# A change to a kernel

A Trainium2 kernel in raw Bass. Each change is traced through the code before it is run; then its result is given, and at the end why.

## The inputs

From the reference program:

~~~python
kernel_name = 'mk_adaln_ffn_d1_seqx_r4_637a3e'
_drawn_inputs = setup_inputs
def setup_inputs(seed: int=0):
    np.random.seed(seed)
    _w = jnp.asarray
    def _rec_inputs():
        import jax
        import jax.numpy as jnp
        _rk = jax.random.key(seed)
        x = -0.000125 + 0.9999 * jax.random.normal(jax.random.fold_in(_rk, 1), (32, 64, 256), jnp.float32)
        _lenS = 64 - jax.random.randint(jax.random.fold_in(_rk, 7), (32,), 0, max(1, 64 // 4) + 1, jnp.int32)
        _lenS2 = 64 - jax.random.randint(jax.random.fold_in(_rk, 8), (32,), 0, max(1, 64 // 4) + 1, jnp.int32)
        cond_1024 = jax.random.uniform(jax.random.fold_in(_rk, 11), (32, 256), jnp.float32, 0.0, 0.999927)
        return (x, cond_1024)
    x, cond_1024 = _rec_inputs()
    def _L0_cond_setup():
        import jax, jax.numpy as jnp
        import numpy as np
        DT = 0.001
        key = jax.random.key(seed)
        k1, k2 = jax.random.split(key)
        inputs = jax.random.normal(k1, (16, 512, 256), dtype=jnp.float32)
        initial_state = jax.random.uniform(k2, (16, 256), dtype=jnp.float32)
        return {'inputs': inputs, 'initial_state': initial_state}
    _L0_cond_all = _L0_cond_setup()
    _L0_cond_in = {k: v for k, v in _L0_cond_all.items() if k in ()}
    del _L0_cond_all
    def _L0_ffn_setup():
        import jax, jax.numpy as jnp
        import numpy as np
        HID, FFN, E, K = (256, 1024, 8, 2)
        CAP_FACTOR = 1.25
        key = jax.random.key(seed)
        k1, k2, k3, k4 = jax.random.split(key, 4)
        B, T = (4, 512)
        x = jax.random.normal(k1, (B, T, HID), dtype=jnp.float32)
        router_w = jax.random.normal(k2, (E, HID), dtype=jnp.float32) * 0.02
        w1 = jax.random.normal(k3, (E, HID, FFN), dtype=jnp.float32) * 0.02
        w2 = jax.random.normal(k4, (E, FFN, HID), dtype=jnp.float32) * 0.02
        return {'x': x, 'router_w': router_w, 'w1': w1, 'w2': w2}
    _L0_ffn_all = _L0_ffn_setup()
    _L0_ffn_in = {k: v for k, v in _L0_ffn_all.items() if k in ('router_w', 'w1', 'w2')}
    del _L0_ffn_all
    return {'x': x, 'cond_1024': cond_1024, 'L0_ffn_router_w': _L0_ffn_in['router_w'], 'L0_ffn_w1': _L0_ffn_in['w1'], 'L0_ffn_w2': _L0_ffn_in['w2']}
def setup_inputs(seed=0):
    import zlib
    import numpy as np
    out = dict(_drawn_inputs(seed))
    spreads = {}
    factors = {}
    for name, (base, spread) in spreads.items():
        noise = np.random.default_rng([zlib.crc32(name.encode()), seed]).standard_normal(out[name].shape)
        drawn = base * np.exp(spread * noise) if base else spread * noise
        out[name] = jnp.asarray(drawn.astype(out[name].dtype))
    for name, factor in factors.items():
        out[name] = (out[name] * factor).astype(out[name].dtype)
    return out
~~~

## The kernel

This version passes the check below. Parts that the changes do not touch are left out, as marked.

~~~python
from contextlib import ExitStack
import concourse.bass as bass
import numpy as np
from concourse import mybir
F32 = mybir.dt.float32
F32R = mybir.dt.float32r
BF16 = mybir.dt.bfloat16
I32 = mybir.dt.int32
U32 = mybir.dt.uint32
ALU = mybir.AluOpType
ACT = mybir.ActivationFunctionType
AX_X = mybir.AxisListType.X
AX_XY = mybir.AxisListType.XY
P = 128
DT = np.float32(0.001)
SPIKE = float(np.float32(1.0) / DT)
TOP_K = 2
CAP_FACTOR = 1.25
HALF_ULP = 2.0 ** -25
RUN_MAX = 0.49
FAR = 4096.0
def adaln_ffn_kernel(nc, x, cond, router_w, w1, w2, out):
    B, T, H = x.shape
    E, _, FFN = w1.shape
    N = B * T
    TILES = N // P
    BPT = P // T
    KC = H // P
    FC = FFN // P
    CAP = max(1, int(CAP_FACTOR * N / E * TOP_K))
    ST = 2
    SLOTS = ST * P
    PAIRS = P
    EVENTS = P
    JM = 8
    D = E // 2
    INFO = PAIRS + JM + 2
    X_MAX = RUN_MAX / (T * float(DT)) - 0.05
    XG = TILES // 2
    GW = 2 * H
    x_tiles = x.rearrange("(j h) t c -> (h t) j c", h=BPT)
    out_tiles = out.rearrange("(j h) t c -> (h t) j c", h=BPT)
    out_rows = out.rearrange("b t c -> (b t) c")
    w1_rows = w1.rearrange("e h f -> (e h) f")
    with ExitStack() as ctx:
        def sb(name, shape, dt=F32):
            return ctx.enter_context(nc.sbuf_tensor(name, shape, dt))
        def psum(name, shape, dt=F32):
            return ctx.enter_context(nc.psum_tensor(name, shape, dt))
        def sem(name):
            return ctx.enter_context(nc.semaphore(name))
# ... lines 52 to 58 left out
        slot1 = sb("slot1", [P, SLOTS], BF16)
        place = sb("place", [P, EVENTS], BF16)
# ... lines 61 to 64 left out
        first_two = sb("first_two", [P, TOP_K * E])
        desc = sb("desc", [P, E])
        carry = sb("carry", [P, TILES])
        cond3 = sb("cond3", [3 * B, H])
        theta = sb("theta", [3 * B, H])
        theta_r = sb("theta_r", [3 * B, H])
# ... lines 71 to 73 left out
        in_range = sb("in_range", [3 * B, H])
# ... lines 75 to 80 left out
        x_sb = sb("x_sb", [P, TILES, H])
        RING = 4
        rate = sb("rate", [P, RING, 2, H])
        theta_tok = sb("theta_tok", [P, TILES, H])
        XW = H + 4
        floors = sb("floors", [P, RING, 2, H], BF16)
        spikes = sb("spikes", [P, TILES, XW], BF16)
        x_top = sb("x_top", [P, XG])
        count = sb("count", [P, TILES])
        active = sb("active", [P, TILES], BF16)
        before = sb("before", [P, TILES + 1])
        rank_t = sb("rank_t", [P, TILES])
        slot_of = sb("slot_of", [P, TILES])
        to_slot = sb("to_slot", [P, TILES, SLOTS], BF16)
        spikesT = sb("spikesT", [P, KC, SLOTS], BF16)
        slot_info = sb("slot_info", [P, ST, 3])
        chan = sb("chan", [P, ST, JM])
# ... lines 98 to 105 left out
        token_no = sb("token_no", [P, ST])
        inactive = sb("inactive", [P, ST])
        unused = sb("unused", [P, ST])
        base = sb("base", [P, ST, TOP_K * E])
        rank_s = sb("rank_s", [P, ST, TOP_K * E])
        kept = sb("kept", [P, ST, TOP_K * E])
        routed = sb("routed", [P, ST, 2 * E], BF16)
        pair_at = sb("pair_at", [P, ST, E])
        places = sb("places", [P, ST, 2 * E])
# ... lines 115 to 123 left out
        PI = 4
        pair_info = sb("pair_info", [P, ST, PI, E], BF16)
        slot_map = sb("slot_map", [P, ST, E, INFO], BF16)
        from_start = sb("from_start", [P, ST, E, EVENTS], BF16)
        from_end = sb("from_end", [P, ST, E, EVENTS], BF16)
# ... lines 129 to 137 left out
        WR = 4
        w2_sb = sb("w2_sb", [P, WR, FC, H])
        w2_hi = sb("w2_hi", [P, 3, FC, H], F32R)
        w2_lo = sb("w2_lo", [P, 2, FC, H], F32R)
# ... lines 142 to 151 left out
        ffn_out = floors[:, 0:2, :, :].rearrange("p a b c -> p (a b c)").bitcast(F32).rearrange(
            "p (t c) -> p t c", t=ST)
        out_index = sb("out_index", [P, ST], I32)
        NV = 8 + 1 + ST + 1 + 2 * ST * E
        faults = sb("faults", [P, NV])
        fine = sb("fine", [P, NV])
        fine_sum = sb("fine_sum", [P, 1])
# ... lines 159 to 181 left out
        GQ = 4
        NQ = TILES // GQ
        V = 28
# ... lines 185 to 194 left out
        masks = sem("masks")
# ... lines 196 to 201 left out
        vec = sem("vec")
# ... lines 203 to 205 left out
        router_t = sem("router_t")
        router_out = sem("router_out")
        rates = sem("rates")
        counted = sem("counted")
        cums = sem("cums")
        floored = sem("floored")
        diffs = sem("diffs")
        spikes_out = sem("spikes_out")
        act_set = sem("act_set")
        info_set = sem("info_set")
        prefixed = sem("prefixed")
        slotted = sem("slotted")
        compactT = sem("compactT")
        spikesT_out = sem("spikesT_out")
        informed = sem("informed")
        keyed_mm = sem("keyed_mm")
        logits = sem("logits")
        shift_set = sem("shift_set")
# ... lines 224 to 233 left out
        w2_hi_set = sem("w2_hi_set")
        w2_lo_set = sem("w2_lo_set")
# ... lines 236 to 270 left out
        CUM = [bank[i] for i in range(3)]
        DIF = [bank[3 + i] for i in range(3)]
        TH = [bank[6 + i] for i in range(2)]
        within_ps = bank[7][:, 32:32 + TILES]
        total_ps_s = bank[7][:, 64:64 + TILES]
        slotsT_ps = [bank[k][:, 0:SLOTS] for k in range(KC)]
        info_ps = bank[6][:, 32:32 + ST * 3].rearrange("p (t i) -> p t i", t=ST)
        keyed_ps = [bank[2 + t][:, 0:H] for t in range(ST)]
        logit_s = bank[4][:, 0:ST * E].rearrange("p (t e) -> p t e", t=ST)
        rank_ps_s = bank[5][:, 0:ST * 2 * E].rearrange("p (t e) -> p t e", t=ST)
        place_ps = bank[4][:, 64:64 + ST * 2 * E].rearrange("p (t e) -> p t e", t=ST)
        pair_ps = bank[0][:, 32:32 + PI * E].rearrange("p (e i) -> p e i", e=E)
        verdict_ps = bank[6][0:1, 0:1]
        MAP = [bank[i][:, 0:INFO] for i in (0, 1, 6, 7)]
        OUT = [bank[t][:, 0:H] for t in range(ST)]
        HID = [[bank[2], bank[3]], [bank[4], bank[5]]]
        Y = [bank[6][:, 0:H], bank[7][:, 0:H]]
        CH = FC // 2
# ... lines 289 to 296 left out
        def _(sp):
            sp.dma_start(cond3[:, :], cond.unsqueeze(0).to_broadcast([3, B, H])).then_inc(small_in, 16)
            for g in range(XG):
                sp.dma_start(x_sb[:, 2 * g:2 * g + 2, :], x_tiles[:, 2 * g:2 * g + 2, :]).then_inc(x_in[g], 16)
            for e in range(E):
                if e >= WR:
                    sp.wait_ge(w2_lo_set, e - WR + 1)
                sp.dma_start(w2_sb[:, e % WR, :, :], w2[e].rearrange("(f p) c -> p f c", p=P)).then_inc(w2_in[e], 16)
                if e == 1:
                    for g in range(XG):
                        sp.wait_ge(x_in[g], 16)
                    sp.dma_start(out_tiles, x_sb[:, :, :]).then_inc(copied, 16)
            sp.wait_ge(copied, 16)
            sp.wait_ge(added, 16 * ST)
            sp.wait_ge(verdict_set, 1)
            with sp.If(sp.value_load(verdict[0:1, 0:1]) != P * NV):
                with sp.Fori(0, TILES) as j:
                    sp.wait_ge(g_rates, j + 1)
                    sp.dma_start(g_x[:, :], x_tiles[:, bass.ds(j, 1), :].rearrange("p a c -> p (a c)")).then_inc(gx_in, 16)
                with sp.Fori(0, E // 2) as pair:
                    for side in range(2):
                        e = pair * 2 + side
                        sp.wait_ge(y_mm, pair * (2 * NQ) + 1)
                        sp.dma_start(g_w1[:, side, :, :], w1[bass.ds(e, 1), :, :].rearrange("e (k p) f -> p (e k) f", p=P)).then_inc(w_in[side], 16)
                        sp.dma_start(g_w2[:, side, :, :], w2[bass.ds(e, 1), :, :].rearrange("e (k p) c -> p (e k) c", p=P)).then_inc(w_in[side], 16)
                sp.wait_ge(y_add, E * NQ * GQ + 1)
                sp.dma_start(out_tiles, g_acc[:, :, :]).then_inc(out_done, 16)
                sp.wait_ge(out_done, 16)
        @block.gpsimd
        def _(pool):
# ... lines 327 to 351 left out
            def numbers(out, pattern, base=0, step=0):
                return g.iota(out, pattern, base=base, channel_multiplier=step,
                              allow_small_or_imprecise_dtypes=True)
            g.memset(ones_b[:, :], 1.0).then_inc(masks, 1)
            g.memset(zeros_b[:, :], 0.0).then_inc(masks, 1)
            numbers(slot1[:, :], [[1, SLOTS]], 1).then_inc(slot1_set, 1)
            numbers(spikes[:, :, H], [[0, TILES]], step=1).then_inc(masks, 1)
            numbers(spikes[:, :, H + 1], [[1, TILES]]).then_inc(masks, 1)
            g.memset(carry[:, :], 1.0).then_inc(masks, 1)
            g.memset(before[:, 0:1], 0.0).then_inc(masks, 1)
            numbers(place[:, :], [[1, EVENTS]]).then_inc(masks, 1)
            numbers(eight[:, :], [[1, JM]]).then_inc(masks, 1)
            numbers(part[:, :], [[0, 1]], step=1).then_inc(masks, 1)
            numbers(slot_no[:, :], [[P, ST]], step=1).then_inc(masks, 1)
            numbers(desc[:, :], [[-1, E]], E).then_inc(masks, 1)
            g.memset(first_two[:, :], 0.0).then_inc(consts, 1)
            g.memset(faults[:, XG:XG + 1], 0.0).then_inc(masks, 1)
            for e in range(E):
                g.memset(slot_map[:, :, e, INFO - 1:INFO], float(e % 2)).then_inc(masks, 1)
            pool.wait_ge(consts, 10)
            g.memset(first_two[:, 0:1], 1.0).then_inc(masks, 1)
            g.memset(first_two[:, E + 1:E + 2], 1.0).then_inc(masks, 1)
            pool.wait_ge(slot1_set, 1)
            for k in range(KC):
                g.affine_select(out=key_diag[:, k, :], in_=slot1[:, k * P:(k + 1) * P], compare_op=ALU.is_equal,
                                fill=0.0, base=0, pattern=[[-1, P]], channel_multiplier=1).then_inc(masks, 1)
            for d in range(D):
                g.memset(w1_got[:, d, :], 0.0).then_inc(cleared, 1)
            pool.wait_ge(cleared, D)
            for d in range(D):
                pool.wait_ge(indexed, d + 1)
                g.indirect_dma_start(
                    out=w1_got[:, d, :], out_offset=None, in_=w1_rows[:, :],
                    in_offset=bass.IndirectOffsetOnAxis(ap=w1_index[:, d:d + 1], axis=0),
                    bounds_check=E * H - 1, oob_is_err=False, compute_op=ALU.bypass).then_inc(w1_in[d], 16)
            pool.wait_ge(copied, 16)
            for t in range(ST):
                pool.wait_ge(out_set, t + 1)
                g.indirect_dma_start(
                    out=out_rows[:, :], out_offset=bass.IndirectOffsetOnAxis(ap=out_index[:, t:t + 1], axis=0),
                    in_=ffn_out[:, t, :], in_offset=None, bounds_check=N - 1, oob_is_err=False,
                    compute_op=ALU.add).then_inc(added, 16)
            pool.wait_ge(added, 16 * ST)
        MASKS = 30
        @block.tensor
        def _(pe):
            def spread_theta(g):
                if g >= 2:
                    pe.wait_ge(theta_out, g - 1)
                for i in range(2):
                    j = 2 * g + i
                    mm = nc.tensor.matmul(TH[g % 2][:, i * H:(i + 1) * H],
                                          spread[:, BPT * j:BPT * (j + 1), :].rearrange("k b t -> k (b t)"),
                                          theta3[:, :], start=True, stop=True)
                mm.then_inc(thetas, 1)
            def cumulate(g):
                pe.wait_ge(rates, g + 1)
                if g >= 3:
                    pe.wait_ge(floored, g - 2)
                nc.tensor.matmul(CUM[g % 3][:, 0:GW], cum_seq[:, :],
                                 rate[:, g % RING, :, :].rearrange("p j c -> p (j c)"),
                                 start=True, stop=True).then_inc(cums, 1)
            def difference(g):
                pe.wait_ge(floored, g + 1)
                if g >= 3:
                    pe.wait_ge(counted, 2 * (g - 2))
                nc.tensor.matmul(DIF[g % 3][:, 0:GW], step_seq[:, :],
                                 floors[:, g % RING, :, :].rearrange("p j c -> p (j c)"),
                                 start=True, stop=True).then_inc(diffs, 1)
# ... lines 421 to 436 left out
            pe.wait_ge(act_set, 1)
            pe.wait_ge(masks, MASKS)
            nc.tensor.matmul(within_ps, cum_tile[:, :], active[:, :], start=True, stop=True)
            nc.tensor.matmul(total_ps_s, ones_b[:, :], active[:, :], start=True, stop=True).then_inc(prefixed, 1)
            pe.wait_ge(info_set, 1)
            for j in range(TILES):
                pe.wait_ge(slotted, j + 1)
                for k in range(KC):
                    mm = nc.tensor.matmul(slotsT_ps[k], spikes[:, j, k * P:(k + 1) * P], to_slot[:, j, :],
                                          start=(j == 0), stop=(j == TILES - 1))
            mm.then_inc(compactT, 1)
            pe.wait_ge(router_out, 1)
            for t in range(ST):
                for j in range(TILES):
                    mm = nc.tensor.matmul(info_ps[:, t, :], to_slot[:, j, t * P:(t + 1) * P], spikes[:, j, H:H + 3],
                                          start=(j == 0), stop=(j == TILES - 1))
            mm.then_inc(informed, 1)
            pe.wait_ge(spikesT_out, KC)
            for t in range(ST):
                for i, k in ((i, k) for i in range(3) for k in range(KC)):
                    mm = nc.tensor.matmul(logit_s[:, t, :], spikesT[:, k, t * P:(t + 1) * P], router3[:, i, k, :],
# ... lines 458 to 464 left out
            def count_slots(dst, src):
                for t in range(ST):
                    mm = nc.tensor.matmul(dst[:, t, :], cum_tile[:, :], src[:, t, :], start=True, stop=(t == 0))
                    for before_t in range(t):
                        mm = nc.tensor.matmul(dst[:, t, :], ones_b[:, :], src[:, before_t, :],
                                              start=False, stop=(before_t == t - 1))
                return mm
# ... lines 472 to 482 left out
            mm.then_inc(placed, 1)
            def make_map(d):
                pe.wait_ge(maps_set, d + 1)
                n = 0
                for e in (2 * d, 2 * d + 1):
                    for edge in (from_start, from_end):
                        for t in range(ST):
                            mm = nc.tensor.matmul(MAP[d], edge[:, t, e, :], slot_map[:, t, e, :],
                                                  start=(n == 0), stop=(n == 4 * ST - 1))
                            n += 1
                mm.then_inc(mapped, 1)
            def take_pairs():
                pe.wait_ge(info_set2, 1)
                for e in range(E):
                    for t in range(ST):
                        mm = nc.tensor.matmul(pair_ps[:, e, :], slot_map[:, t, e, 0:PAIRS], pair_info[:, t, :, e],
                                              start=(t == 0), stop=(t == ST - 1))
                mm.then_inc(pair_mm, 1)
            def hidden(d):
                pe.wait_ge(w1_in[d], 16)
                pe.wait_ge(map_out, d + 1)
                for half in range(2):
                    if d >= 2:
                        pe.wait_ge(h_done, 4 * (d - 2) + 2 * half + 2)
                    for i in range(CH):
                        f = half * CH + i
                        mm = nc.tensor.matmul(HID[d % 2][half][:, i * PAIRS:(i + 1) * PAIRS],
                                              w1_got[:, d, f * P:(f + 1) * P], ev_pair[:, d, :], start=True, stop=True)
                    mm.then_inc(h_ready, 1)
# ... lines 512 to 533 left out
            def combine(d):
                pe.wait_ge(y_set, 2 * d + 2)
                pe.wait_ge(paired, d + 1)
                for t in range(ST):
                    mm = nc.tensor.matmul(OUT[t], to_out[:, d, t * P:(t + 1) * P], y[:, d % 2, :],
                                          start=(d == 0), stop=(d == D - 1))
                    if d == D - 1:
                        mm.then_inc(combined, 1)
# ... lines 542 to 600 left out
        def _(act):
            act.dma_start(router_rows[:, :], router_w).then_inc(few_in, 16)
            def take_theta(g):
                act.wait_ge(thetas, g + 1)
                nc.scalar.copy(theta_tok[:, 2 * g:2 * g + 2, :].rearrange("p j c -> p (j c)"), TH[g % 2][:, 0:GW]).then_inc(theta_out, 1)
            def take_spikes(g):
                act.wait_ge(diffs, g + 1)
                for i in range(2):
                    j = 2 * g + i
                    nc.scalar.activation(spikes[:, j, 0:H], DIF[g % 3][:, i * H:(i + 1) * H], ACT.Copy,
                                         accum_out=count[:, j:j + 1]).then_inc(counted, 1)
# ... lines 612 to 619 left out
            def round_w2(e):
                act.wait_ge(w2_in[e], 16)
                if e >= 3:
                    act.wait_ge(y_ready, e - 2)
                nc.scalar.copy(w2_hi[:, e % 3, :, :], w2_sb[:, e % WR, :, :]).then_inc(w2_hi_set, 1)
            def take_map(d):
                act.wait_ge(info_out, d + 1)
                nc.scalar.copy(ev_pair[:, d, :], MAP[d][:, 0:PAIRS]).then_inc(map_out, 1)
            def gelu(d):
                if d >= 2:
                    act.wait_ge(y_ready, 2 * (d - 1))
                for half in range(2):
                    act.wait_ge(h_ready, 2 * d + half + 1)
                    for dst in (hT_hi, hT):
                        nc.scalar.activation(dst[:, d % 2, half * CH:(half + 1) * CH, :].rearrange("p f n -> p (f n)"),
                                             HID[d % 2][half][:, 0:CH * PAIRS], ACT.Gelu, scale=SPIKE).then_inc(h_done, 1)
            round_w2(0)
            round_w2(1)
            act.wait_ge(compactT, 1)
            for k in range(KC):
                nc.scalar.copy(spikesT[:, k, :], slotsT_ps[k]).then_inc(spikesT_out, 1)
            act.wait_ge(shift_set, 1)
            nc.scalar.activation(expo[:, :, :], shifted[:, :, :], ACT.Exp).then_inc(exps, 1)
            act.wait_ge(warmed, 1)
            nc.scalar.activation(warm[:, 2:3], warm[:, 0:1], ACT.Gelu).then_inc(warmed, 1)
            round_w2(2)
            for d in range(D - 1):
                take_map(d)
            gelu(0)
            take_map(D - 1)
# ... lines 650 to 674 left out
        def _(dve):
            v = nc.vector
            steps = [0]
            def link(ins):
                steps[0] += 1
                ins.then_inc(vec, 1)
                dve.wait_ge(vec, steps[0])
            def loose(ins):
                steps[0] += 1
                ins.then_inc(vec, 1)
# ... lines 685 to 697 left out
            def take_rates(g):
                dve.wait_ge(x_in[g], 16)
                v.tensor_scalar(rate[:, g % RING, :, :], x_sb[:, 2 * g:2 * g + 2, :], 0.0, float(DT),
                                ALU.max, ALU.mult).then_inc(rates, 1)
# ... lines 702 to 720 left out
            dve.wait_ge(counted, TILES)
            v.tensor_scalar(active[:, :], count[:, :], 0.5, None, ALU.is_gt).then_inc(act_set, 1)
            v.tensor_copy(spikes[:, :, H + 2], count[:, :]).then_inc(info_set, 1)
            dve.wait_ge(act_set, 1)
            dve.wait_ge(masks, MASKS)
            dve.wait_ge(prefixed, 1)
            link(v.tensor_tensor_scan(before[:, 1:TILES + 1], carry[:, :], total_ps_s, 0.0, ALU.mult, ALU.add))
            link(v.tensor_tensor(rank_t[:, :], within_ps, before[:, 0:TILES], ALU.add))
            link(v.tensor_tensor(slot_of[:, :], rank_t[:, :], active[:, :], ALU.mult))
            for j in range(TILES):
                v.tensor_scalar(to_slot[:, j, :], slot1[:, :], slot_of[:, j:j + 1], None, ALU.is_equal).then_inc(slotted, 1)
            loose(v.tensor_scalar(unused[:, :], slot_no[:, :], before[:, TILES:TILES + 1], FAR, ALU.is_ge, ALU.mult))
            dve.wait_ge(informed, 1)
            link(v.tensor_copy(slot_info[:, :, :], info_ps))
            link(v.scalar_tensor_tensor(token_no[:, :], slot_info[:, :, 1], float(P), slot_info[:, :, 0], ALU.mult, ALU.add))
            link(v.tensor_tensor(inactive[:, :], token_no[:, :], slot_no[:, :], ALU.subtract))
            for t in range(ST):
                loose(v.tensor_scalar(base[:, t, :], first_two[:, :], inactive[:, t:t + 1], unused[:, t:t + 1], ALU.mult, ALU.add))
            loose(v.tensor_tensor(out_index[:, :], token_no[:, :], unused[:, :], ALU.add))
            dve.wait_ge(logits, 1)
            link(v.tensor_reduce(top_l[:, :], logit_s, AX_X, ALU.max))
            v.tensor_tensor(shifted[:, :, :], logit_s, top_l[:, :].unsqueeze(2).to_broadcast([P, ST, E]),
                            ALU.subtract).then_inc(shift_set, 1)
            dve.wait_ge(exps, 1)
            for t in range(ST):
                loose(v.max(best[:, t, :], expo[:, t, :]))
            dve.wait_ge(vec, steps[0])
            for t in range(ST):
                loose(v.max_index(best_at[:, t, :], best[:, t, :], expo[:, t, :]))
            dve.wait_ge(vec, steps[0])
            for k in range(TOP_K):
                v.tensor_tensor(chosen[:, :, k * E:(k + 1) * E], eight[:, :].unsqueeze(1).to_broadcast([P, ST, E]),
                                best_at[:, :, k].unsqueeze(2).to_broadcast([P, ST, E]), ALU.is_equal).then_inc(chose, 1)
            dve.wait_ge(chose, TOP_K)
            dve.wait_ge(ranked, 1)
            link(v.tensor_tensor(rank_s[:, :, :], rank_ps_s, base[:, :, :], ALU.add))
            link(v.scalar_tensor_tensor(kept[:, :, :], rank_s[:, :, :], float(CAP), chosen[:, :, :], ALU.is_le, ALU.mult))
            link(v.tensor_tensor(routed[:, :, 0:E], kept[:, :, 0:E], kept[:, :, E:2 * E], ALU.add))
            v.tensor_tensor(routed[:, :, E:2 * E], routed[:, :, 0:E],
                            slot_info[:, :, 2].unsqueeze(2).to_broadcast([P, ST, E]), ALU.mult).then_inc(routes, 1)
            dve.wait_ge(keyed_mm, 1)
            for t in range(ST):
                loose(v.max(chan[:, t, :], keyed_ps[t]))
            dve.wait_ge(vec, steps[0])
            for t in range(ST):
                loose(v.tensor_copy(slot_map[:, t, :, PAIRS:PAIRS + JM], chan[:, t, :].unsqueeze(1).to_broadcast([P, E, JM])))
            dve.wait_ge(routes, 1)
            dve.wait_ge(placed, 1)
            loose(v.tensor_tensor(pair_at[:, :, :], place_ps[:, :, 0:E], routed[:, :, 0:E], ALU.mult))
            loose(v.tensor_tensor(ev_start[:, :, :], place_ps[:, :, E:2 * E], routed[:, :, E:2 * E], ALU.subtract))
            loose(v.tensor_copy(places[:, :, :], place_ps))
            dve.wait_ge(vec, steps[0])
            loose(v.tensor_copy(slot_map[:, :, :, PAIRS + JM], ev_start[:, :, :]))
            def make_maps(d):
                for e in (2 * d, 2 * d + 1):
                    for t in range(ST):
                        v.tensor_scalar(from_start[:, t, e, :], place[:, :], ev_start[:, t, e:e + 1], None, ALU.is_ge)
                        v.tensor_scalar(from_end[:, t, e, :], place[:, :], places[:, t, E + e:E + e + 1], -1.0, ALU.is_ge, ALU.mult)
                        ins = v.tensor_scalar(slot_map[:, t, e, 0:PAIRS], slot1[:, 0:PAIRS], pair_at[:, t, e:e + 1], None, ALU.is_equal)
                ins.then_inc(maps_set, 1)
            def make_indices(d):
                one = lambda tile: tile[:, d:d + 1]
                dve.wait_ge(mapped, d + 1)
                v.tensor_copy(ev_info[:, d, :], MAP[d][:, PAIRS:INFO]).then_inc(info_out, 1)
                dve.wait_ge(info_out, d + 1)
                link(v.tensor_scalar(one(nth), ev_info[:, d, JM:JM + 1], -1.0, part[:, 0:1], ALU.mult, ALU.add))
                link(v.scalar_tensor_tensor(nth_chan[:, d, :], eight[:, :], one(nth), ev_info[:, d, 0:JM],
                                            ALU.is_equal, ALU.mult, accum_out=one(ev_chan)))
                loose(v.tensor_scalar(one(ev_far), one(ev_chan), 0.0, FAR, ALU.is_equal, ALU.mult))
                loose(v.scalar_tensor_tensor(one(ev_row), ev_info[:, d, JM + 1:JM + 2], float(H), one(ev_chan),
                                             ALU.mult, ALU.add))
                dve.wait_ge(vec, steps[0])
                v.scalar_tensor_tensor(one(w1_index), one(ev_row), float(2 * d * H - 1), one(ev_far),
                                       ALU.add, ALU.add).then_inc(indexed, 1)
            def split_w2(e):
                dve.wait_ge(w2_hi_set, e + 1)
                if e >= 2:
                    dve.wait_ge(y_ready, e - 1)
                v.tensor_tensor(w2_lo[:, e % 2, :, :], w2_sb[:, e % WR, :, :], w2_hi[:, e % 3, :, :],
                                ALU.subtract).then_inc(w2_lo_set, 1)
            def split_h(d):
                for half in range(2):
                    dve.wait_ge(h_done, 4 * d + 2 * half + 2)
                    at = (slice(None), d % 2, slice(half * CH, (half + 1) * CH), slice(None))
                    v.tensor_tensor(hT_lo[at], hT[at], hT_hi[at], ALU.subtract).then_inc(h_lo_set, 1)
            def take_y(e):
                d = e // 2
                dve.wait_ge(y_ready, e + 1)
                if e % 2 == 0:
                    v.tensor_scalar(y_even[:, d % 2, :], Y[0], pair_gate[:, e:e + 1], None, ALU.mult).then_inc(y_set, 1)
                else:
                    dve.wait_ge(y_set, e)
                    v.scalar_tensor_tensor(y[:, d % 2, :], Y[1], pair_gate[:, e:e + 1], y_even[:, d % 2, :],
                                           ALU.mult, ALU.add).then_inc(y_set, 1)
            def look_at_x(g):
                loose(v.tensor_reduce(x_top[:, g:g + 1], x_sb[:, 2 * g:2 * g + 2, :], AX_XY, ALU.max))
            make_maps(0)
            loose(v.tensor_tensor(top_sum[:, :], best[:, :, 0], best[:, :, 1], ALU.add))
            make_maps(1)
            dve.wait_ge(vec, steps[0])
            loose(v.reciprocal(top_inv[:, :], top_sum[:, :]))
            make_indices(0)
# ... lines 823 to 828 left out
                                      gate[:, :].unsqueeze(2).to_broadcast([P, ST, E]), ALU.mult))
            make_maps(3)
            make_indices(2)
            split_w2(0)
            link(v.tensor_tensor(gates[:, :, :], gates_a[:, :, :], gates_b[:, :, :], ALU.add))
            link(v.tensor_copy(pair_info[:, :, 0, :], gates[:, :, :]))
            link(v.tensor_tensor(gates_r[:, :, :], gates[:, :, :], pair_info[:, :, 0, :], ALU.subtract))
            link(v.tensor_copy(pair_info[:, :, 1, :], gates_r[:, :, :]))
            loose(v.tensor_scalar(pair_info[:, :, 3, :], slot_no[:, :].unsqueeze(2).to_broadcast([P, ST, E]), 1.0, None, ALU.add))
            v.tensor_tensor(pair_info[:, :, 2, :], gates_r[:, :, :], pair_info[:, :, 1, :], ALU.subtract).then_inc(info_set2, 1)
            split_h(0)
            make_indices(3)
# ... lines 841 to 847 left out
            for d in range(D):
                v.tensor_scalar(to_out[:, d, :], slot1[:, :], pair_slot[:, d:d + 1], None, ALU.is_equal).then_inc(paired, 1)
            split_w2(2)
            split_h(1)
            take_y(1)
            split_w2(3)
            look_at_x(0)
            look_at_x(1)
            take_y(2)
            split_w2(4)
            split_h(2)
            take_y(3)
            split_w2(5)
            look_at_x(2)
            look_at_x(3)
            look_at_x(4)
            take_y(4)
            split_w2(6)
            split_h(3)
            take_y(5)
            split_w2(7)
            look_at_x(5)
            look_at_x(6)
            look_at_x(7)
            C = XG
            link(v.tensor_scalar(in_range[:, :], cond3[:, :], 0.0, None, ALU.is_ge))
            link(v.scalar_tensor_tensor(theta_r[:, :], cond3[:, :], 1.0, in_range[:, :], ALU.is_lt, ALU.mult))
            link(v.tensor_reduce(theta[:, 0:1], theta_r[:, :], AX_X, ALU.add))
            loose(v.tensor_scalar(faults[0:3 * B, C:C + 1], theta[:, 0:1], -1.0, float(H), ALU.mult, ALU.add))
            C += 1
            loose(v.tensor_scalar(faults[:, C:C + 1], before[:, TILES:TILES + 1], -float(SLOTS), None, ALU.add))
            C += 1
            link(v.tensor_scalar(chan_hit[:, :, :], chan[:, :, :], 0.0, None, ALU.is_gt))
            link(v.tensor_reduce(hits[:, :], chan_hit[:, :, :], AX_X, ALU.add))
            loose(v.tensor_tensor(faults[:, C:C + ST], hits[:, :], slot_info[:, :, 2], ALU.not_equal))
# ... lines 883 to 885 left out
                                      places[:, :, ends:ends + E], -float(room), None, ALU.add))
                C += ST * E
            assert C == NV
            link(v.tensor_scalar(faults[:, 0:XG], x_top[:, :], -X_MAX, None, ALU.add))
            take_y(6)
            link(v.tensor_scalar(fine[:, :], faults[:, :], 0.0, None, ALU.is_le))
            v.tensor_reduce(fine_sum[:, :], fine[:, :], AX_X, ALU.add).then_inc(summed_up, 1)
            take_y(7)
            dve.wait_ge(verdict_mm, 1)
# ... lines 895 to 903 left out
                def set_up(ins):
                    setup[0] += 1
                    ins.then_inc(turned_out, 1)
                    dve.wait_ge(turned_out, setup[0])
# ... lines 908 to 915 left out
                    def link(ins):
                        done[0] += 1
                        ins.then_inc(g_vec, 1)
                        dve.wait_ge(g_vec, j * V + done[0])
# ... lines 920 to 977 left out
_INS = ["x", "cond_1024", "L0_ffn_router_w", "L0_ffn_w1", "L0_ffn_w2"]
_OUTS = [((32, 64, 256), "float32")]
def kernel(**inputs):
# ... lines 981 to 986 left out
    for name in _INS:
        a = _np.ascontiguousarray(inputs[name])
        arrays[f"in_{name}_dram"] = a
        args.append(nc.dram_tensor(f"in_{name}_dram", a.shape, _mybir.dt.from_np(a.dtype), kind="ExternalInput").ap())
    for i, (shape, dtype) in enumerate(_OUTS):
        dt = _mybir.dt.from_np(_np.dtype(dtype))
        args.append(nc.dram_tensor(f"out_{i}_dram", shape, dt, kind="ExternalOutput").ap())
# ... lines 994 to 997 left out
~~~

## The check

Each version is built for the chip and then run in the instruction-level simulator with its race detector on. The run must end, and the outputs must be finite and agree with the reference within bounds. A version can fail by a data race, a semaphore race, a deadlock, NaN or inf, wrong values, a read of memory that it has not written, or a refusal by the build. The simulator fills memory that was never written with NaN and refuses most reads of bytes that still belong to an earlier tile.

## Change 1, to the kernel above

~~~diff
--- before.py
+++ after.py
@@ -10,7 +10,6 @@
 ALU = mybir.AluOpType
 ACT = mybir.ActivationFunctionType
 AX_X = mybir.AxisListType.X
-AX_XY = mybir.AxisListType.XY
 P = 128
 DT = np.float32(0.001)
 SPIKE = float(np.float32(1.0) / DT)
@@ -36,6 +35,7 @@
     D = E // 2
     INFO = PAIRS + JM + 2
     X_MAX = RUN_MAX / (T * float(DT)) - 0.05
+    POOL_TILES = 3
     XG = TILES // 2
     GW = 2 * H
     x_tiles = x.rearrange("(j h) t c -> (h t) j c", h=BPT)
@@ -85,7 +85,7 @@
         XW = H + 4
         floors = sb("floors", [P, RING, 2, H], BF16)
         spikes = sb("spikes", [P, TILES, XW], BF16)
-        x_top = sb("x_top", [P, XG])
+        x_bound = sb("x_bound", [P, 1])
         count = sb("count", [P, TILES])
         active = sb("active", [P, TILES], BF16)
         before = sb("before", [P, TILES + 1])
@@ -152,7 +152,7 @@
         ffn_out = floors[:, 0:2, :, :].rearrange("p a b c -> p (a b c)").bitcast(F32).rearrange(
             "p (t c) -> p t c", t=ST)
         out_index = sb("out_index", [P, ST], I32)
-        NV = 8 + 1 + ST + 1 + 2 * ST * E
+        NV = 1 + 1 + ST + 1 + 2 * ST * E
         faults = sb("faults", [P, NV])
         fine = sb("fine", [P, NV])
         fine_sum = sb("fine_sum", [P, 1])
@@ -206,6 +206,7 @@
         router_t = sem("router_t")
         router_out = sem("router_out")
         rates = sem("rates")
+        x_seen = sem("x_seen")
         counted = sem("counted")
         cums = sem("cums")
         floored = sem("floored")
@@ -214,9 +215,14 @@
         act_set = sem("act_set")
         info_set = sem("info_set")
         prefixed = sem("prefixed")
+        slots_set = sem("slots_set")
         slotted = sem("slotted")
+        slotted2 = sem("slotted2")
+        pair_at_set = sem("pair_at_set")
+        pairs_mapped = sem("pairs_mapped")
         compactT = sem("compactT")
         spikesT_out = sem("spikesT_out")
+        spikesT_out2 = sem("spikesT_out2")
         informed = sem("informed")
         keyed_mm = sem("keyed_mm")
         logits = sem("logits")
@@ -358,6 +364,7 @@
             numbers(spikes[:, :, H], [[0, TILES]], step=1).then_inc(masks, 1)
             numbers(spikes[:, :, H + 1], [[1, TILES]]).then_inc(masks, 1)
             g.memset(carry[:, :], 1.0).then_inc(masks, 1)
+            g.memset(x_bound[:, :], -X_MAX).then_inc(masks, 1)
             g.memset(before[:, 0:1], 0.0).then_inc(masks, 1)
             numbers(place[:, :], [[1, EVENTS]]).then_inc(masks, 1)
             numbers(eight[:, :], [[1, JM]]).then_inc(masks, 1)
@@ -365,7 +372,7 @@
             numbers(slot_no[:, :], [[P, ST]], step=1).then_inc(masks, 1)
             numbers(desc[:, :], [[-1, E]], E).then_inc(masks, 1)
             g.memset(first_two[:, :], 0.0).then_inc(consts, 1)
-            g.memset(faults[:, XG:XG + 1], 0.0).then_inc(masks, 1)
+            g.memset(faults[:, 1:2], 0.0).then_inc(masks, 1)
             for e in range(E):
                 g.memset(slot_map[:, :, e, INFO - 1:INFO], float(e % 2)).then_inc(masks, 1)
             pool.wait_ge(consts, 10)
@@ -378,12 +385,35 @@
             for d in range(D):
                 g.memset(w1_got[:, d, :], 0.0).then_inc(cleared, 1)
             pool.wait_ge(cleared, D)
-            for d in range(D):
+            pool.wait_ge(slots_set, 1)
+            for j in range(TILES - POOL_TILES, TILES):
+                g.tensor_scalar(to_slot[:, j, :], slot1[:, :], slot_of[:, j:j + 1], None, ALU.is_equal).then_inc(slotted2, 1)
+            def split_w2(e):
+                pool.wait_ge(w2_hi_set, e + 1)
+                g.tensor_tensor(w2_lo[:, e % 2, :, :], w2_sb[:, e % WR, :, :], w2_hi[:, e % 3, :, :],
+                                ALU.subtract).then_inc(w2_lo_set, 1)
+            def map_pairs(d):
+                for e in (2 * d, 2 * d + 1):
+                    for t in range(ST):
+                        ins = g.tensor_scalar(slot_map[:, t, e, 0:PAIRS], slot1[:, 0:PAIRS], pair_at[:, t, e:e + 1],
+                                              None, ALU.is_equal)
+                ins.then_inc(pairs_mapped, 1)
+            def gather(d):
                 pool.wait_ge(indexed, d + 1)
                 g.indirect_dma_start(
                     out=w1_got[:, d, :], out_offset=None, in_=w1_rows[:, :],
                     in_offset=bass.IndirectOffsetOnAxis(ap=w1_index[:, d:d + 1], axis=0),
                     bounds_check=E * H - 1, oob_is_err=False, compute_op=ALU.bypass).then_inc(w1_in[d], 16)
+            split_w2(0)
+            pool.wait_ge(pair_at_set, 1)
+            map_pairs(0)
+            map_pairs(1)
+            gather(0)
+            map_pairs(2)
+            gather(1)
+            map_pairs(3)
+            gather(2)
+            gather(3)
             pool.wait_ge(copied, 16)
             for t in range(ST):
                 pool.wait_ge(out_set, t + 1)
@@ -392,7 +422,7 @@
                     in_=ffn_out[:, t, :], in_offset=None, bounds_check=N - 1, oob_is_err=False,
                     compute_op=ALU.add).then_inc(added, 16)
             pool.wait_ge(added, 16 * ST)
-        MASKS = 30
+        MASKS = 31
         @block.tensor
         def _(pe):
             def spread_theta(g):
@@ -440,7 +470,10 @@
             nc.tensor.matmul(total_ps_s, ones_b[:, :], active[:, :], start=True, stop=True).then_inc(prefixed, 1)
             pe.wait_ge(info_set, 1)
             for j in range(TILES):
-                pe.wait_ge(slotted, j + 1)
+                if j < TILES - POOL_TILES:
+                    pe.wait_ge(slotted, j + 1)
+                else:
+                    pe.wait_ge(slotted2, j + 1 - (TILES - POOL_TILES))
                 for k in range(KC):
                     mm = nc.tensor.matmul(slotsT_ps[k], spikes[:, j, k * P:(k + 1) * P], to_slot[:, j, :],
                                           start=(j == 0), stop=(j == TILES - 1))
@@ -451,7 +484,8 @@
                     mm = nc.tensor.matmul(info_ps[:, t, :], to_slot[:, j, t * P:(t + 1) * P], spikes[:, j, H:H + 3],
                                           start=(j == 0), stop=(j == TILES - 1))
             mm.then_inc(informed, 1)
-            pe.wait_ge(spikesT_out, KC)
+            pe.wait_ge(spikesT_out, 1)
+            pe.wait_ge(spikesT_out2, 1)
             for t in range(ST):
                 for i, k in ((i, k) for i in range(3) for k in range(KC)):
                     mm = nc.tensor.matmul(logit_s[:, t, :], spikesT[:, k, t * P:(t + 1) * P], router3[:, i, k, :],
@@ -483,6 +517,7 @@
             mm.then_inc(placed, 1)
             def make_map(d):
                 pe.wait_ge(maps_set, d + 1)
+                pe.wait_ge(pairs_mapped, d + 1)
                 n = 0
                 for e in (2 * d, 2 * d + 1):
                     for edge in (from_start, from_end):
@@ -636,13 +671,16 @@
             round_w2(0)
             round_w2(1)
             act.wait_ge(compactT, 1)
-            for k in range(KC):
-                nc.scalar.copy(spikesT[:, k, :], slotsT_ps[k]).then_inc(spikesT_out, 1)
+            nc.scalar.copy(spikesT[:, 0, :], slotsT_ps[0]).then_inc(spikesT_out, 1)
             act.wait_ge(shift_set, 1)
             nc.scalar.activation(expo[:, :, :], shifted[:, :, :], ACT.Exp).then_inc(exps, 1)
             act.wait_ge(warmed, 1)
             nc.scalar.activation(warm[:, 2:3], warm[:, 0:1], ACT.Gelu).then_inc(warmed, 1)
             round_w2(2)
+            act.wait_ge(informed, 1)
+            act.wait_ge(masks, MASKS)
+            nc.scalar.activation(to_slot[:, :, :].rearrange("p j s -> p (j s)"), x_sb[:, :, :].rearrange("p j c -> p (j c)"),
+                                 ACT.Relu, bias=x_bound[:, 0:1], accum_out=faults[:, 0:1]).then_inc(x_seen, 1)
             for d in range(D - 1):
                 take_map(d)
             gelu(0)
@@ -726,21 +764,32 @@
             dve.wait_ge(prefixed, 1)
             link(v.tensor_tensor_scan(before[:, 1:TILES + 1], carry[:, :], total_ps_s, 0.0, ALU.mult, ALU.add))
             link(v.tensor_tensor(rank_t[:, :], within_ps, before[:, 0:TILES], ALU.add))
-            link(v.tensor_tensor(slot_of[:, :], rank_t[:, :], active[:, :], ALU.mult))
-            for j in range(TILES):
+            v.tensor_tensor(slot_of[:, :], rank_t[:, :], active[:, :], ALU.mult).then_inc(slots_set, 1)
+            dve.wait_ge(slots_set, 1)
+            for j in range(TILES - POOL_TILES):
                 v.tensor_scalar(to_slot[:, j, :], slot1[:, :], slot_of[:, j:j + 1], None, ALU.is_equal).then_inc(slotted, 1)
             loose(v.tensor_scalar(unused[:, :], slot_no[:, :], before[:, TILES:TILES + 1], FAR, ALU.is_ge, ALU.mult))
+            dve.wait_ge(compactT, 1)
+            v.tensor_copy(spikesT[:, 1, :], slotsT_ps[1]).then_inc(spikesT_out2, 1)
+            C = 1
+            link(v.tensor_scalar(in_range[:, :], cond3[:, :], 0.0, None, ALU.is_ge))
+            link(v.scalar_tensor_tensor(theta_r[:, :], cond3[:, :], 1.0, in_range[:, :], ALU.is_lt, ALU.mult))
+            link(v.tensor_reduce(theta[:, 0:1], theta_r[:, :], AX_X, ALU.add))
+            loose(v.tensor_scalar(faults[0:3 * B, C:C + 1], theta[:, 0:1], -1.0, float(H), ALU.mult, ALU.add))
+            C += 1
+            loose(v.tensor_scalar(faults[:, C:C + 1], before[:, TILES:TILES + 1], -float(SLOTS), None, ALU.add))
+            C += 1
             dve.wait_ge(informed, 1)
             link(v.tensor_copy(slot_info[:, :, :], info_ps))
             link(v.scalar_tensor_tensor(token_no[:, :], slot_info[:, :, 1], float(P), slot_info[:, :, 0], ALU.mult, ALU.add))
             link(v.tensor_tensor(inactive[:, :], token_no[:, :], slot_no[:, :], ALU.subtract))
-            for t in range(ST):
-                loose(v.tensor_scalar(base[:, t, :], first_two[:, :], inactive[:, t:t + 1], unused[:, t:t + 1], ALU.mult, ALU.add))
-            loose(v.tensor_tensor(out_index[:, :], token_no[:, :], unused[:, :], ALU.add))
             dve.wait_ge(logits, 1)
             link(v.tensor_reduce(top_l[:, :], logit_s, AX_X, ALU.max))
             v.tensor_tensor(shifted[:, :, :], logit_s, top_l[:, :].unsqueeze(2).to_broadcast([P, ST, E]),
                             ALU.subtract).then_inc(shift_set, 1)
+            for t in range(ST):
+                loose(v.tensor_scalar(base[:, t, :], first_two[:, :], inactive[:, t:t + 1], unused[:, t:t + 1], ALU.mult, ALU.add))
+            loose(v.tensor_tensor(out_index[:, :], token_no[:, :], unused[:, :], ALU.add))
             dve.wait_ge(exps, 1)
             for t in range(ST):
                 loose(v.max(best[:, t, :], expo[:, t, :]))
@@ -752,21 +801,21 @@
                 v.tensor_tensor(chosen[:, :, k * E:(k + 1) * E], eight[:, :].unsqueeze(1).to_broadcast([P, ST, E]),
                                 best_at[:, :, k].unsqueeze(2).to_broadcast([P, ST, E]), ALU.is_equal).then_inc(chose, 1)
             dve.wait_ge(chose, TOP_K)
+            dve.wait_ge(keyed_mm, 1)
+            loose(v.max(chan[:, 0, :], keyed_ps[0]))
             dve.wait_ge(ranked, 1)
             link(v.tensor_tensor(rank_s[:, :, :], rank_ps_s, base[:, :, :], ALU.add))
             link(v.scalar_tensor_tensor(kept[:, :, :], rank_s[:, :, :], float(CAP), chosen[:, :, :], ALU.is_le, ALU.mult))
             link(v.tensor_tensor(routed[:, :, 0:E], kept[:, :, 0:E], kept[:, :, E:2 * E], ALU.add))
             v.tensor_tensor(routed[:, :, E:2 * E], routed[:, :, 0:E],
                             slot_info[:, :, 2].unsqueeze(2).to_broadcast([P, ST, E]), ALU.mult).then_inc(routes, 1)
-            dve.wait_ge(keyed_mm, 1)
-            for t in range(ST):
-                loose(v.max(chan[:, t, :], keyed_ps[t]))
+            loose(v.max(chan[:, 1, :], keyed_ps[1]))
             dve.wait_ge(vec, steps[0])
             for t in range(ST):
                 loose(v.tensor_copy(slot_map[:, t, :, PAIRS:PAIRS + JM], chan[:, t, :].unsqueeze(1).to_broadcast([P, E, JM])))
             dve.wait_ge(routes, 1)
             dve.wait_ge(placed, 1)
-            loose(v.tensor_tensor(pair_at[:, :, :], place_ps[:, :, 0:E], routed[:, :, 0:E], ALU.mult))
+            v.tensor_tensor(pair_at[:, :, :], place_ps[:, :, 0:E], routed[:, :, 0:E], ALU.mult).then_inc(pair_at_set, 1)
             loose(v.tensor_tensor(ev_start[:, :, :], place_ps[:, :, E:2 * E], routed[:, :, E:2 * E], ALU.subtract))
             loose(v.tensor_copy(places[:, :, :], place_ps))
             dve.wait_ge(vec, steps[0])
@@ -775,8 +824,7 @@
                 for e in (2 * d, 2 * d + 1):
                     for t in range(ST):
                         v.tensor_scalar(from_start[:, t, e, :], place[:, :], ev_start[:, t, e:e + 1], None, ALU.is_ge)
-                        v.tensor_scalar(from_end[:, t, e, :], place[:, :], places[:, t, E + e:E + e + 1], -1.0, ALU.is_ge, ALU.mult)
-                        ins = v.tensor_scalar(slot_map[:, t, e, 0:PAIRS], slot1[:, 0:PAIRS], pair_at[:, t, e:e + 1], None, ALU.is_equal)
+                        ins = v.tensor_scalar(from_end[:, t, e, :], place[:, :], places[:, t, E + e:E + e + 1], -1.0, ALU.is_ge, ALU.mult)
                 ins.then_inc(maps_set, 1)
             def make_indices(d):
                 one = lambda tile: tile[:, d:d + 1]
@@ -793,6 +841,8 @@
                 v.scalar_tensor_tensor(one(w1_index), one(ev_row), float(2 * d * H - 1), one(ev_far),
                                        ALU.add, ALU.add).then_inc(indexed, 1)
             def split_w2(e):
+                if e == 1:
+                    dve.wait_ge(w2_lo_set, 1)
                 dve.wait_ge(w2_hi_set, e + 1)
                 if e >= 2:
                     dve.wait_ge(y_ready, e - 1)
@@ -812,8 +862,6 @@
                     dve.wait_ge(y_set, e)
                     v.scalar_tensor_tensor(y[:, d % 2, :], Y[1], pair_gate[:, e:e + 1], y_even[:, d % 2, :],
                                            ALU.mult, ALU.add).then_inc(y_set, 1)
-            def look_at_x(g):
-                loose(v.tensor_reduce(x_top[:, g:g + 1], x_sb[:, 2 * g:2 * g + 2, :], AX_XY, ALU.max))
             make_maps(0)
             loose(v.tensor_tensor(top_sum[:, :], best[:, :, 0], best[:, :, 1], ALU.add))
             make_maps(1)
@@ -829,7 +877,6 @@
                                       gate[:, :].unsqueeze(2).to_broadcast([P, ST, E]), ALU.mult))
             make_maps(3)
             make_indices(2)
-            split_w2(0)
             link(v.tensor_tensor(gates[:, :, :], gates_a[:, :, :], gates_b[:, :, :], ALU.add))
             link(v.tensor_copy(pair_info[:, :, 0, :], gates[:, :, :]))
             link(v.tensor_tensor(gates_r[:, :, :], gates[:, :, :], pair_info[:, :, 0, :], ALU.subtract))
@@ -851,32 +898,16 @@
             split_h(1)
             take_y(1)
             split_w2(3)
-            look_at_x(0)
-            look_at_x(1)
             take_y(2)
             split_w2(4)
             split_h(2)
             take_y(3)
             split_w2(5)
-            look_at_x(2)
-            look_at_x(3)
-            look_at_x(4)
             take_y(4)
             split_w2(6)
             split_h(3)
             take_y(5)
             split_w2(7)
-            look_at_x(5)
-            look_at_x(6)
-            look_at_x(7)
-            C = XG
-            link(v.tensor_scalar(in_range[:, :], cond3[:, :], 0.0, None, ALU.is_ge))
-            link(v.scalar_tensor_tensor(theta_r[:, :], cond3[:, :], 1.0, in_range[:, :], ALU.is_lt, ALU.mult))
-            link(v.tensor_reduce(theta[:, 0:1], theta_r[:, :], AX_X, ALU.add))
-            loose(v.tensor_scalar(faults[0:3 * B, C:C + 1], theta[:, 0:1], -1.0, float(H), ALU.mult, ALU.add))
-            C += 1
-            loose(v.tensor_scalar(faults[:, C:C + 1], before[:, TILES:TILES + 1], -float(SLOTS), None, ALU.add))
-            C += 1
             link(v.tensor_scalar(chan_hit[:, :, :], chan[:, :, :], 0.0, None, ALU.is_gt))
             link(v.tensor_reduce(hits[:, :], chan_hit[:, :, :], AX_X, ALU.add))
             loose(v.tensor_tensor(faults[:, C:C + ST], hits[:, :], slot_info[:, :, 2], ALU.not_equal))
@@ -886,7 +917,8 @@
                                       places[:, :, ends:ends + E], -float(room), None, ALU.add))
                 C += ST * E
             assert C == NV
-            link(v.tensor_scalar(faults[:, 0:XG], x_top[:, :], -X_MAX, None, ALU.add))
+            dve.wait_ge(x_seen, 1)
+            dve.wait_ge(vec, steps[0])
             take_y(6)
             link(v.tensor_scalar(fine[:, :], faults[:, :], 0.0, None, ALU.is_le))
             v.tensor_reduce(fine_sum[:, :], fine[:, :], AX_X, ALU.add).then_inc(summed_up, 1)
~~~

### Trace

1. Hunks in order.
- `AX_XY` goes; `POOL_TILES = 3` comes.
- `x_top` [P, 8] becomes `x_bound` [P, 1]; `NV` has 1 in place of 8.
- New semaphores: `x_seen`, `slots_set`, `slotted2`, `pair_at_set`, `pairs_mapped`, `spikesT_out2`.
- Pool: `x_bound` memset; the zeroed `faults` column moves to 1; new `to_slot` tiles 13..15, `split_w2(0)` and `map_pairs`, interleaved with gathers. `MASKS` 31.
- PE: waits on `slotted2`, `spikesT_out2`, `pairs_mapped`.
- ACT: copies only bank 0 into `spikesT`; one Relu over `x_sb` into `to_slot`, with its sum in `faults[:, 0:1]`.
- DVE: 13 `to_slot` tiles, the bank 1 copy, early theta checks, later `base`/`out_index`, split `chan`, no pair maps, no `split_w2(0)`, no `look_at_x`; `x_seen` wait.

2. `MASKS`. One `masks` increment is added (`x_bound`), so 30 becomes 31. The `faults` memset only changes its column. Some of the 30 are in left-out lines, but the difference is exact.

3. `to_slot` production. DVE increments `slots_set` on `slot_of` and waits for it itself, replacing the link. It then writes j = 0..12, `slotted` 1..13. Pool waits `slots_set` 1 and writes j = 13, 14, 15, `slotted2` 1..3. PE at j = 0 waits `slotted` 1; at j = 12 waits 13; at j = 13 waits `slotted2` 14 − 13 = 1; at j = 15 waits 3. Pool's input `slot1` is its own write and `pool.wait_ge(slot1_set, 1)` precedes. All operands are SBUF, so the PSUM prohibition on Pool is not touched. Values 1..256 are exact in bf16. No tile is missed or written twice.

4. `spikesT`. ACT reads bank 0 and DVE reads bank 1, both after `compactT`. The Trainium skill's PSUM page calls two engines in one bank and quadrant a collision; these are two banks. What does PE write meanwhile? The info matmuls go to bank 6; the logits wait for both semaphores. DVE waits `compactT` after its 13 tiles, and Pool's three depend only on `slots_set`, so there is no cycle.

5. Early theta checks. `theta` and `theta_r` get rewritten before `informed`, and `in_range` is written there. Could an earlier reader be alive? The first computation of `theta` and `theta_r` is left out. By `counted` = 16, every `diffs`, hence the floors and the theta spreading that feed them, has completed in the printed pipeline. The checks themselves rebuild each value from `cond3` with links. Columns: `C` = 1 for theta, 2 for the slot count, 3 on leaving. Rows 96..127 of column 1 come from `faults[:, 1:2]`, whose memset is covered by the DVE's `masks` wait. Later: 3..4 hits, 5..36 places; end 37. `NV` = 1 + 1 + 2 + 1 + 32 = 37, so `assert C == NV` holds.

6. Reordered `base`, `out_index`. `base` reads `inactive` (linked) and `unused` (covered by later links' full `vec` counts). It is read by `rank_s`, after `dve.wait_ge(vec, steps[0])` following `best`. `out_index` is still before every later step that could announce it; the `out_set` increment is left out.

7. `chan`. Now `keyed_mm` is awaited before `routes` is incremented. Does PE issue the keyed matmuls only after waiting `routes`? Those lines are left out. The printed inputs to keyed are `spikesT` and `key_diag`, neither dependent on `routes`; the order cannot be settled further from print. `chan[:, 1]` is read from bank 3 while placing uses bank 4. `hidden(0)`, which rewrites banks 2 and 3, needs `w1_in[0]`, hence `indexed`, issued by DVE afterwards. No collision there.

8. Pair maps. `pair_at` increments `pair_at_set`; Pool waits 1 and then writes `slot_map[..., 0:PAIRS]`. DVE writes columns 128..136 and Pool's memset column 137; disjoint. Only the fourth instruction of each `map_pairs` increments. Does that cover the other three? The Trainium skill's GPSIMD page warns that consecutive Pool instructions are no barrier between cores, but each core starts N+1 after finishing its share of N, and completion needs all eight cores. Each core owns the same 16 partitions throughout, so the last completion covers all four. PE waits `pairs_mapped` d + 1.

9. Circularity. Pool: maps 0, 1, gather 0, map 2, gather 1, map 3, gathers 2, 3. `gather(0)` needs `indexed` 1, needing `mapped` 1, needing map 0: earlier. `gather(1)` needs `mapped` 2: map 1 is earlier. `gather(2)` needs map 2 and `gather(3)` needs map 3, both earlier. `split_w2(0)` first needs `w2_hi_set` 1, from ACT's `round_w2(0)` at its start. No cycle.

10. `take_pairs` reads all pair columns but waits only `info_set2`, which previously followed all DVE maps and now says nothing of Pool's map 3. `make_map(3)` carries the missing wait if PE issues it first; that call order is left out. `MAP[d]` has four banks, so all four maps can run ahead. `pair_ps` also shares bank 0 with `MAP[0]`. Not provable as a fault from print.

11. `w2_lo_set` now has two incrementers. Pool gives 1; DVE's `split_w2(1)` first does `dve.wait_ge(w2_lo_set, 1)`. So value e + 1 still means splits 0..e. SP at e = 4 waits 1, meaning Pool has finished reading slot 0, with ACT ordered before it by `w2_hi_set`. At e = 7 it waits 4. `w2_lo[:, 0]` is rewritten by `split_w2(2)` behind `y_ready` 1. The operands are the same SBUF fp32 and F32R tensors; the Trainium skill does not say how Pool rounds F32R.

12. Relu. `x_sb` and `to_slot` both hold 16 × 256 = 4096 per partition. Is `to_slot` still in use? ACT waits `informed`, which PE raises on the last matmul reading it, and PE had waited for all 16 writers. `x_sb` arrivals reach ACT through `rates` and the chain to `compactT`; SP's copy only reads. `x_bound` is covered by `masks`. ACT has already passed `shift_set`, which follows `informed` on PE, so nothing new blocks. Relu is in every table set according to the Trainium skill's ScalarE page.

13. Verdict value. `X_MAX` = 0.49 / 0.064 − 0.05 ≈ 7.61; normal draws over 524,288 values stay far below, so every Relu is 0 and the sum is 0; `is_le` 0 gives 1. DVE waits `x_seen` and `vec` before `fine`, so all 37 columns are written. The total is P × 37, matching `P * NV`.

14. Removed names. `AX_XY` and `x_top` have no remaining printed use; a use in left-out lines cannot be excluded.

15. Weighing. The riskiest access is the Relu's overwrite of `to_slot`, closed by `act.wait_ge(informed, 1)`; next is Pool's share of `slot_map`, closed by `pe.wait_ge(pairs_mapped, d + 1)`, with PE's order at `take_pairs` and the keyed matmuls as residual doubt. No printed line shows a fault, so the forecast is a pass.

Verdict before the run: it passes the check (chance of passing: 80 in 100).

### Result

The version passed the check.

## Why change 1 passed

A near version failed with a data race:

~~~text
RaceCondition: Single-core race (core 0)
READ(faults) without proper synchronization with prior op WRITE(faults) which is DVE instruction #184, but this READ is only synchronized with DVE instructions through #183.
Prior Instruction I-1564 : DVE TensorTensor wait:S[vec]>=76 out=[dt.float32@faults_set+3:[[37, 128], [1, 2]]] in=[dt.float32@hits_set:[[2, 128], [1, 2]], dt.float32@slot_info_set+2:[[6, 128], [3, 2]]] op=AluOpType.not_equal  update:S[vec]++1
[cut]
~~~

From that version to this one:

~~~diff
--- before.py
+++ after.py
@@ -919,4 +919,5 @@
             assert C == NV
             dve.wait_ge(x_seen, 1)
+            dve.wait_ge(vec, steps[0])
             take_y(6)
             link(v.tensor_scalar(fine[:, :], faults[:, :], 0.0, None, ALU.is_le))
~~~

The weak point is the DVE's own reads of `faults`. The writes of the hits columns use `loose`, which increments `vec` without waiting. The parent's `link(v.tensor_scalar(faults[:, 0:XG], x_top[:, :], -X_MAX, None, ALU.add))` came after them, and its wait to `steps[0]` covered those earlier writes before `fine` read all columns. Change 1 removes that link, because ACT now writes column 0. `dve.wait_ge(x_seen, 1)` orders ACT's column only, and `take_y(6)` waits on `y_ready`, not on `vec`. The added `dve.wait_ge(vec, steps[0])` restores the cover.

The near version differs only by that line. Its message names the `not_equal` write at `faults_set+3`, with row 37 and two columns, which is `faults[:, C:C + ST]` at `C` = 3. The read was synchronized only through DVE instruction #183, and the write is #184. The message names only the write; the reader is likely the `fine` instruction. The rule, from the message, is that program order on DVE does not order a read after a write; the Vector engine page agrees, though it also measured that one intervening DVE op removes the stale read. Here `take_y(6)` intervenes, so harm on a chip is open; not run.

The trace in hindsight. The forecast was right. Step 13 decided it: "DVE waits `x_seen` and `vec` before `fine`". It did not say that the removed `x_top` link had carried this wait, and step 15 ranked the Relu and the pair maps above it.

Step 7 is false in "The printed inputs to keyed are `spikesT` and `key_diag`": no keyed matmul is printed, so neither are its operands. Step 9 is loose in placing `round_w2(0)` at ACT's start: the `act.wait_ge(compactT, 1)` right after the two `round_w2` calls needs `counted`, so ACT's `take_spikes` calls come before them. Its finding of no cycle still stands.

Steps 7 and 10 rested on left-out PE lines. The pass settles, for the simulator, that waiting for `keyed_mm` before `routes` makes no deadlock and that `take_pairs` meets no race; step 14's doubt about a leftover use of a removed name is settled too.

To carry over. When a change removes a DVE instruction whose wait also covered earlier increment-only writes, check that a wait to the full count still stands before the next DVE read of those bytes.
